# A change to a kernel

A Trainium2 kernel in raw Bass. Each change is traced through the code before it is run; then its result is given, and at the end why.

## The inputs

The reference program's inputs, by name, type and shape:

~~~text
x: float32 [16, 512, 128]
adj: float32 [16, 512, 512]
nodemask: float32 [16, 512]
L0_gnn_weight: float32 [256, 128]
L0_gnn_bias: float32 [128]
L1_gnn_weight: float32 [5, 128, 128]
L1_gnn_w_ih: float32 [384, 128]
L1_gnn_w_hh: float32 [384, 128]
L1_gnn_b_ih: float32 [384]
L1_gnn_b_hh: float32 [384]
~~~

## The kernel

This version passes the check below. Parts that the changes do not touch are left out, as marked.

~~~python
from contextlib import ExitStack
import concourse.bass as bass
from concourse import mybir
ALU = mybir.AluOpType
ACT = mybir.ActivationFunctionType
F32 = mybir.dt.float32
F32R = mybir.dt.float32r
P = 128
LAYERS = 5
LN_EPS = 1e-5
ROW_EPS = 1e-8
UNITS = ((0, 0), (1, 2), (2, 4), (0, 1), (1, 3))
SLOTS = len(UNITS)
LAST = UNITS.index((2, LAYERS - 1))
FIRST_WINDOWS = (((0, 0), None, None, None, (0, 1)),
                 ((0, 0), (1, 2), (0, 1), None, (1, 3)))
LAST_WINDOWS = (((0, 0), (1, 2), (0, 1), (2, 4), (0, 2)),
                ((2, 3), (1, 3), (2, 4), None, None),
                (None, (2, 4), None, None, None))
def units_of(batches, n):
    if 0 <= n < 2:
        return FIRST_WINDOWS[n]
    if batches - 1 <= n < batches + 2:
        return LAST_WINDOWS[n - batches + 1]
    return tuple(u if 0 <= n - u[0] < batches else None for u in UNITS)
def place(batches, batch, layer):
    for n in range(batch, batch + 3):
        if (n - batch, layer) in units_of(batches, n):
            return n, units_of(batches, n).index((n - batch, layer))
def count(batches, n, slot, layers):
    return sum(
        unit is not None and unit[1] in layers
        for m in range(0, n + 1)
        for s, unit in enumerate(units_of(batches, m))
        if m < n or s < slot
    )
class Window:
    def __init__(self, batches, first, trip=None):
        self.batches, self.first, self.trip = batches, first, trip
    def value(self, of_number):
        start = of_number(self.first)
        if self.trip is None:
            return start
        return self.trip * (of_number(self.first + 1) - start) + start
    def batch(self, back):
        return self.value(lambda n: n - back)
    def unit(self, slot):
        return units_of(self.batches, self.first)[slot]
    def unit_before(self, slot):
        if self.first == 1 and slot >= 3:
            return self.unit(2) if slot == 4 else None
        if slot == 0:
            return units_of(self.batches, self.first - 1)[SLOTS - 1]
        return self.unit(slot - 1)
    def home(self, slot):
        back, layer = self.unit(slot)
        return self.home_of(self.first - back, layer)
    def home_made(self, slot):
        back, layer = self.unit_before(slot)
        return self.home_of(self.first - (slot == 0) - back, layer + 1)
    def home_of(self, batch, layer):
        return LAYERS - 1 - layer if batch == self.batches - 1 and layer in (3, 4) else layer
    def next_turned(self, slot):
        if self.first == self.batches and slot == 2:
            return Window(self.batches, self.first + 1), 1
        if self.first == self.batches + 1:
            return None
        if self.first == 1 and slot in (2, 3):
            return (self, 4) if slot == 2 else None
        after = (self, slot + 1) if slot + 1 < SLOTS else (Window(self.batches, self.first + 1, self.trip), 0)
        unit = after[0].unit(after[1])
        return after if unit and unit[1] > 0 else None
    def end_slot(self):
        return 2 if self.batches - 1 <= self.first < self.batches + 1 else 1
    def idles(self):
        return self.first == self.batches + 1
    def prepares(self):
        return -1 <= self.first < self.batches - 1
    def finishes(self):
        return 3 <= self.first < self.batches + 3
    def ramps(self):
        return self.first < 2
    def leads(self):
        return self.first < 1
    def makes_parts(self):
        return self.prepares() and self.first > 0
    def loads(self):
        return -1 <= self.first < self.batches - 2
    def units(self, slot, layers=range(LAYERS)):
        return self.value(lambda n: count(self.batches, n, slot, layers))
    def carried(self, slot):
        return self.units(slot, range(LAYERS - 1))
    def turned(self, slot):
        return self.units(slot, range(1, LAYERS))
    def until_made(self, slot, layers=range(LAYERS)):
        def up_to(n):
            back, layer = units_of(self.batches, n)[slot]
            m, s = place(self.batches, n - back, layer - 1)
            return count(self.batches, m, s + 1, layers)
        return self.value(up_to)
    def prepared(self, each, k):
        return self.value(lambda n: each * (n + 1) + k)
    def young(self, each, k):
        return self.value(lambda n: each * n + k)
    def finished(self, each, k):
        return self.value(lambda n: each * (n - 3) + k)
    def freed(self, each=1):
        return self.value(lambda n: each * (n - 2))
    def last_layers(self):
        def up_to(n):
            m, s = place(self.batches, n - 3, LAYERS - 1)
            return count(self.batches, m, s + 1, range(LAYERS))
        return self.value(up_to)
def program(nc, x, xt, adj, adjt, mask, w0, b0, wlt, wiht, whht, gru_b, out):
    B, N, D = x.shape
    C = N // P
    G = 3
    assert D == P and N == 512 and wlt.shape[0] == LAYERS and B >= 6
    with ExitStack() as ctx:
        def sb(name, shape, dtype=F32):
            return ctx.enter_context(nc.sbuf_tensor(name, shape, dtype))
        def bank(name):
            return ctx.enter_context(nc.psum_tensor(name, [P, 512], F32))
        def sem(name):
            return ctx.enter_context(nc.semaphore(name))
# ... lines 126 to 150 left out
        RING, KEPT = 4, 4
        WARM = 11
# ... lines 153 to 155 left out
        h_hi = [sb(f"h_hi{i}", [P, N], F32R) for i in range(LAYERS)]
        h_lo = [sb(f"h_lo{i}", [P, N], F32R) for i in range(LAYERS)]
# ... lines 158 to 192 left out
        ps_b = [bank(f"ps_b{i}") for i in range(3)]
# ... lines 194 to 231 left out
        s_stats1 = sem("s_stats1")
# ... lines 233 to 241 left out
        s_h0_hi = sem("s_h0_hi")
        s_h0_lo = sem("s_h0_lo")
# ... lines 244 to 260 left out
        s_h = sem("s_h")
        s_h_hi = sem("s_h_hi")
# ... lines 263 to 271 left out
        def raw(ap):
            return ap.bitcast(F32)
        def all_windows(window, eng):
            for n in range(3):
                window(Window(B, n))
            with eng.Fori(0, B - 4) as trip:
                window(Window(B, 3, trip))
            for n in range(B - 1, B + 3):
                window(Window(B, n))
        def turned_bank(w):
            return ps_b[1] if w.leads() else ps_tok
# ... lines 283 to 286 left out
            def load_xt(b):
                sp.dma_start(xt_in[:], xt[b]).then_inc(s_xt_in, 16)
            def load_adjt(b):
                sp.dma_start(adjt_in[:], adjt[b].rearrange("(c p) m -> p c m", p=P)).then_inc(s_adjt_in, 16)
            def load_x(b):
                sp.dma_start(x_in[:], x[b].rearrange("(c p) d -> p c d", p=P)).then_inc(s_x_in, 16)
            def load_adj(b):
                sp.dma_start(adj_in[:], adj[b].rearrange("(c p) m -> p c m", p=P)).then_inc(s_adj_in, 16)
# ... lines 295 to 344 left out
        def _(pool):
# ... lines 346 to 351 left out
            def first():
                pool.wait_ge(s_whh, 1)
                nc.gpsimd.tensor_tensor(whh_lo[:], whh_t[:], raw(whh_hi[:]), ALU.subtract).then_inc(s_whh, 1)
                pool.wait_ge(s_xt_hi, 2)
                nc.gpsimd.tensor_tensor(xt_lo[:], xt_in[:], raw(xt_hi[:]), ALU.subtract).then_inc(s_xt_lo, 1)
                pool.wait_ge(s_var1, 1)
                nc.gpsimd.tensor_tensor(rstd1[:], var1[:], minus_half[:], ALU.pow).then_inc(s_rstd1, 1)
                pool.wait_ge(s_x1_lo, 1)
                for j in range(C):
                    pool.wait_ge(s_adjt_hi, C + j + 1)
                    nc.gpsimd.tensor_tensor(adjt_lo[:, j, :], second_adjt[:, j, :], raw(adjt_hi[:, j, :]),
                                            ALU.subtract).then_inc(s_adjt_lo, 1)
            def window(w):
                def adjt_lo_of(j):
                    pool.wait_ge(s_adjt_hi, w.prepared(C, j + 1))
                    nc.gpsimd.tensor_tensor(adjt_lo[:, j, :], adjt_in[:, j, :], raw(adjt_hi[:, j, :]),
                                            ALU.subtract).then_inc(s_adjt_lo, 1)
                def rstd1_of_batch():
                    pool.wait_ge(s_var1, w.prepared(1, 1))
                    nc.gpsimd.tensor_tensor(rstd1[:], var1[:], minus_half[:], ALU.pow).then_inc(s_rstd1, 1)
# ... lines 372 to 386 left out
                for slot in range(SLOTS):
# ... lines 388 to 390 left out
                    if w.prepares():
# ... lines 392 to 397 left out
                        if slot == 4 and not w.ramps():
                            pool.wait_ge(s_x1_hi, w.prepared(1, 1))
                            nc.gpsimd.tensor_tensor(tok_lo[:], x1[:].rearrange("p c d -> p (c d)"),
                                                    raw(tok_hi[:]), ALU.subtract).then_inc(s_x1_lo, 1)
                    if w.prepares() and slot == 3 and not w.leads():
                        rstd1_of_batch()
                    if w.finishes() and slot == 2 and (w.prepares() or w.idles()):
                        last_norm()
                    if w.unit_before(slot) and made < LAYERS:
                        pool.wait_ge(s_h_hi, w.carried(slot))
                        nc.gpsimd.tensor_tensor(h_lo[new][:], h[new][:], raw(h_hi[new][:]),
                                                ALU.subtract).then_inc(s_h_lo, 1)
                    if slot == 4 and w.prepares() and not w.ramps():
                        pool.wait_ge(s_h0_hi, w.prepared(1, 1))
                        nc.gpsimd.tensor_tensor(h_lo[0][:], h[0][:], raw(h_hi[0][:]),
                                                ALU.subtract).then_inc(s_h0_lo, 1)
                    if w.unit(slot):
                        pool.wait_ge(s_z, w.units(slot + 1))
                        nc.gpsimd.tensor_tensor(z_h[:], z_gate[:], h[own][:], ALU.mult).then_inc(s_zh, 1)
                    if slot == w.end_slot() and w.finishes() and not w.prepares() and not w.idles():
                        last_norm()
                    if slot == 3 and w.leads():
                        rstd1_of_batch()
            first()
            all_windows(window, pool)
        @block.scalar
        def _(act):
# ... lines 425 to 427 left out
            nc.scalar.activation(first_sigmoid[:], minus_half[:], ACT.Sigmoid)
            def evacuate(dst, src):
                return nc.scalar.activation(dst, src, ACT.Copy)
            def y_hi_of(half, made):
                act.wait_ge(s_xw, made)
                evacuate(y_hi[:, 2 * half:2 * half + 2, 0:D],
                         ps_b[half][:].rearrange("p (c k d) -> p c k d", c=2, k=2)[:, :, 1, :]).then_inc(s_y_hi, 1)
            def row_sum_of(c, of):
                nc.scalar.activation(sum_of[:, c, :], of[:, c, :], ACT.Copy,
                                     accum_out=row_sum[:, c:c + 1]).then_inc(s_row_sum, 1)
            def first():
                act.wait_ge(s_w0, 16)
                evacuate(w0_hi[:], w0_in[:]).then_inc(s_w0, 1)
                for half in range(2):
                    ts = slice(half * 2 * P, (half + 1) * 2 * P)
                    act.wait_ge(s_first_xt[half], 16)
                    evacuate(xt_hi[:, ts], xt_in[:, ts]).then_inc(s_xt_hi if half else s_first_xt_hi, 1)
                for j in range(C):
                    act.wait_ge(s_first_adjt[j], 16)
                    evacuate(adjt_hi[:, j, :], adjt_in[:, j, :]).then_inc(s_adjt_hi, 1)
                    if j < 2:
                        y_hi_of(j, j + 1)
                for c in (0, 1):
                    act.wait_ge(s_first_adj[c], 16)
                    row_sum_of(c, adj_in)
                act.wait_ge(s_nsum, 1)
                evacuate(mean_t[:], ps_b[2][:]).then_inc(s_nsum_out, 1)
                for l in range(LAYERS):
                    if l == 0:
                        act.wait_ge(s_whh_in, 16)
                        evacuate(whh_hi[:], whh_t[:]).then_inc(s_whh, 1)
                    if l == 1:
                        act.wait_ge(s_xt_in, 32)
                        evacuate(xt_hi[:], xt_in[:]).then_inc(s_xt_hi, 1)
                    act.wait_ge(s_w_prod, l + 1)
                    evacuate(wc_hi[:, l, :], product_bank[l][:, 0:G * D]).then_inc(s_wc_hi, 1)
                for c in range(C):
                    act.wait_ge(s_x1, c + 1)
                    last = evacuate(tok_hi[:, c * P:(c + 1) * P], x1[:, c, :])
                last.then_inc(s_x1_hi, 1)
                act.wait_ge(s_x1t, 1)
                evacuate(h_hi[0][:], ps_b[2][:]).then_inc(s_h0_hi, 1)
                act.wait_ge(s_second_adjt, 16)
                for j in (0, 1):
                    evacuate(adjt_hi[:, j, :], second_adjt[:, j, :]).then_inc(s_adjt_hi, 1)
                y_hi_of(0, 3)
                y_hi_of(1, 4)
            def window(w):
                def adjt_hi_of(j):
                    evacuate(adjt_hi[:, j, :], adjt_in[:, j, :]).then_inc(s_adjt_hi, 1)
                def xt_hi_of_batch():
                    act.wait_ge(s_xt_in, w.prepared(16, 16))
                    evacuate(xt_hi[:], xt_in[:]).then_inc(s_xt_hi, 1)
                def mean_t_of_batch():
                    act.wait_ge(s_nsum, w.prepared(1, 1))
                    evacuate(mean_t[:], ps_b[2][:]).then_inc(s_nsum_out, 1)
                def h0_of_batch():
                    act.wait_ge(s_x1t, w.prepared(1, 1))
                    evacuate(h[0][:], ps_b[1][:]).then_inc(s_h0, 1)
                def h0_hi_of_batch():
                    act.wait_ge(s_h0, w.prepared(1, 1))
                    evacuate(h_hi[0][:], h[0][:]).then_inc(s_h0_hi, 1)
                def agg_hi_of(slot):
                    act.wait_ge(s_agg, w.units(slot + 1))
                    evacuate(agg_hi[:], ps_tok[:]).then_inc(s_agg_hi, 1)
                def x1_hi_of_batch():
                    act.wait_ge(s_x1, w.prepared(C, C))
                    evacuate(tok_hi[:], x1[:].rearrange("p c d -> p (c d)")).then_inc(s_x1_hi, 1)
                def h0_parts_of_batch():
                    act.wait_ge(s_x1t, w.prepared(1, 1))
                    evacuate(h_hi[0][:], ps_b[1][:]).then_inc(s_h0_hi, 1)
                if w.prepares() and not w.ramps():
                    kept = act.snap(w.batch(-1) % KEPT)
                for slot in range(SLOTS):
                    made = w.unit_before(slot)[1] + 1 if w.unit_before(slot) else None
                    if w.makes_parts() and slot == 0 and w.first > 1:
                        xt_hi_of_batch()
                    if slot == 4 and w.first == 1:
                        agg_hi_of(slot)
                    if w.unit_before(slot):
                        act.wait_ge(s_npre, w.units(slot))
                        nc.scalar.activation(ps_in[:], ps_in[:], ACT.Tanh,
                                             bias=bih_cols[:, 2:3]).then_inc(s_n, 1)
                    if slot == 0 and 1 <= w.first < 3:
                        act.wait_ge(s_h0_lo, w.young(1, 1))
                        evacuate(h[0][:], ps_b[1][:]).then_inc(s_h0, 1)
                    if w.unit(slot) and not (slot == 4 and w.first == 1):
                        agg_hi_of(slot)
                    if slot == 0 and w.first == 1:
                        xt_hi_of_batch()
                    if w.prepares():
# ... lines 519 to 522 left out
                        if slot == 0 and w.first == 0:
                            for j in (2, 3):
                                evacuate(adjt_hi[:, j, :], second_adjt[:, j, :]).then_inc(s_adjt_hi, 1)
                            act.wait_ge(s_h0_lo, 1)
                            evacuate(h[0][:], ps_b[2][:]).then_inc(s_h0, 1)
                            act.wait_ge(s_second_adj, 16)
                            row_sum_of(0, second_adj)
                        if slot == 1 and w.first > 0:
                            act.wait_ge(s_adj_in, w.prepared(16, 16))
                            for c in range(C):
                                row_sum_of(c, adj_in)
                        if slot == 1 and w.leads():
                            row_sum_of(2, second_adj)
                            mean_t_of_batch()
                            row_sum_of(3, second_adj)
                        if slot == 4 and not w.ramps():
                            act.wait_ge(s_agg, w.units(slot + 1))
                            act.wait_ge(s_x1, w.prepared(C, C))
                            evacuate(tok_hi[:], x1[:].rearrange("p c d -> p (c d)")).then_inc(s_x1_hi, 1)
                            evacuate(x1_kept[:, bass.ds(kept, 1), :, :].rearrange("p o c d -> p (o c d)"),
                                     x1[:].rearrange("p c d -> p (c d)")).then_inc(s_x1_kept, 1)
                    if w.next_turned(slot):
                        v, s = w.next_turned(slot)
                        act.wait_ge(s_tok, v.turned(s + 1))
                        evacuate(tok_hi[:], turned_bank(w)[:]).then_inc(s_tok_hi, 1)
                    if w.unit_before(slot) and made < LAYERS and not w.leads():
                        act.wait_ge(s_h, w.units(slot))
                        new = w.home_made(slot)
                        evacuate(h_hi[new][:], h[new][:]).then_inc(s_h_hi, 1)
                    if slot == 3 and w.leads():
                        new = w.home_made(1)
                        evacuate(h_hi[new][:], h[new][:]).then_inc(s_h_hi, 1)
                        evacuate(x1_kept[:, 0, :, :].rearrange("p c d -> p (c d)"),
                                 x1[:].rearrange("p c d -> p (c d)")).then_inc(s_x1_kept, 1)
                    if w.makes_parts() and slot == 0:
                        y_hi_of(0, w.prepared(2, 1))
                        y_hi_of(1, w.prepared(2, 2))
                    if w.prepares() and slot == 4 and not w.ramps():
                        h0_of_batch()
                    if w.prepares() and slot == 1 and not w.leads():
                        mean_t_of_batch()
                    if w.unit(slot):
                        act.wait_ge(s_r_sum, w.units(slot + 1))
                        if w.first == 0 and slot == 0:
                            act.wait_ge(s_rz, 1)
                        if w.first > 0 or slot > 0:
                            act.wait_ge(s_rhn, w.units(slot))
                        nc.scalar.activation(r_gate[:], ps_r[:], ACT.Sigmoid, bias=rz_bias[:, 0:1]).then_inc(s_r, 1)
                    if slot == 4 and w.first == 1:
                        x1_hi_of_batch()
                    if w.prepares() and slot == 4 and not w.ramps():
                        h0_hi_of_batch()
                    if w.unit(slot):
                        act.wait_ge(s_z_sum, w.units(slot + 1))
                        if w.first > 0 or slot > 0:
                            act.wait_ge(s_h, w.units(slot))
                        nc.scalar.activation(z_gate[:], ps_z[:], ACT.Sigmoid, bias=rz_bias[:, 1:2]).then_inc(s_z, 1)
                    if slot == 4 and w.ramps():
                        if w.leads():
                            x1_hi_of_batch()
                        h0_parts_of_batch()
                    if slot == 0 and 1 <= w.first < 3:
                        evacuate(x1_kept[:, w.first % KEPT, :, :].rearrange("p c d -> p (c d)"),
                                 x1[:].rearrange("p c d -> p (c d)")).then_inc(s_x1_kept, 1)
                    if w.prepares():
                        if slot == 0 and w.first >= 1:
                            adjt_hi_of(2)
                            adjt_hi_of(3)
                        if slot == 0 and w.first == 0:
                            row_sum_of(1, second_adj)
            first()
            all_windows(window, act)
        @block.vector
        def _(dve):
            def low_part(dst, src, hi):
                return nc.vector.tensor_tensor(dst, src, raw(hi), ALU.subtract)
            def product_low(layers):
                for l in layers:
                    dve.wait_ge(s_wc_hi, l + 1)
                    low_part(wc_lo[:, l, :], product_bank[l][:, 0:G * D], wc_hi[:, l, :]).then_inc(s_wc_lo, 1)
            def parts(half):
                return ps_b[half][:].rearrange("p (c k d) -> p c k d", c=2, k=2)
            def own_of(half):
                nc.vector.tensor_tensor(own[:, 2 * half:2 * half + 2, :], parts(half)[:, :, 0, :],
                                        bias0[:].rearrange("p (o d) -> p o d", o=1).to_broadcast([P, 2, D]),
                                        ALU.add).then_inc(s_own, 1)
            def row_inverse(made):
                dve.wait_ge(s_row_sum, C * made)
                nc.vector.tensor_scalar(row_eps[:], row_sum[:], ROW_EPS, None, ALU.add).then_inc(s_rinv, 1)
            def first_edges(cs):
                for c in cs:
                    dve.wait_ge(s_first_adj[c], 16)
                    nc.vector.tensor_scalar(edges[:, 0, c, :], adj_in[:, c, :], 0.0, None,
                                            ALU.not_equal).then_inc(s_edges, 1)
            def first():
                w = Window(B, -1)
                dve.wait_ge(s_w0, 17)
                low_part(w0_lo[:], w0_in[:], w0_hi[:]).then_inc(s_w0, 1)
                dve.wait_ge(s_first_xt_hi, 1)
                low_part(xt_lo[:, 0:2 * P], xt_in[:, 0:2 * P], xt_hi[:, 0:2 * P]).then_inc(s_first_xt_lo, 1)
                dve.wait_ge(s_xt_hi, 1)
                low_part(xt_lo[:, 2 * P:N], xt_in[:, 2 * P:N], xt_hi[:, 2 * P:N]).then_inc(s_xt_lo, 1)
                for j in range(C):
                    dve.wait_ge(s_adjt_hi, j + 1)
                    low_part(adjt_lo[:, j, :], adjt_in[:, j, :], adjt_hi[:, j, :]).then_inc(s_adjt_lo, 1)
                    if j < 2:
                        dve.wait_ge(s_y_hi, j + 1)
                        low_part(y_lo[:, 2 * j:2 * j + 2, 0:D], parts(j)[:, :, 1, :],
                                 y_hi[:, 2 * j:2 * j + 2, 0:D]).then_inc(s_first_y, 1)
                dve.wait_ge(s_bias0, 16)
                own_of(0)
                for c in (2, 3):
                    dve.wait_ge(s_first_adj[c], 16)
                    nc.vector.tensor_reduce(row_sum[:, c:c + 1], adj_in[:, c, :], mybir.AxisListType.X,
                                            ALU.add).then_inc(s_row_sum, 1)
                own_of(1)
                row_inverse(1)
                dve.wait_ge(s_rinv, 1)
                nc.vector.reciprocal(row_inv[:], row_eps[:]).then_inc(s_rinv, 1)
                mean_parts(w)
                residual(w)
                stats1_of(range(C))
                dve.wait_ge(s_stats1, C)
                moments1(w)
                product_low((0,))
                first_edges((0, 1))
                norm1(w)
                first_edges((2, 3))
                dve.wait_ge(s_x1_hi, 1)
                low_part(tok_lo[:], x1[:].rearrange("p c d -> p (c d)"), tok_hi[:]).then_inc(s_x1_lo, 1)
                product_low((1,))
                dve.wait_ge(s_h0_hi, 1)
                low_part(h_lo[0][:], ps_b[2][:], h_hi[0][:]).then_inc(s_h0_lo, 1)
                product_low((2, 3, 4))
                dve.wait_ge(s_small, 2 * 16)
                nc.vector.tensor_tensor(rz_bias[:], bih_cols[:, 0:2], bhh_cols[:, 0:2], ALU.add).then_inc(s_rz, 1)
            def mean_parts(w):
                dve.wait_ge(s_nsum_tok, w.prepared(1, 1))
                dve.wait_ge(s_rinv, w.prepared(2, 2))
                for c in range(C):
                    last = nc.vector.scalar_tensor_tensor(
                        out=ps_b[0][:, c * D:(c + 1) * D], in0=ps_b[0][:, c * D:(c + 1) * D],
                        scalar=row_inv[:, c:c + 1], in1=own[:, c, :], op0=ALU.mult, op1=ALU.add)
                last.then_inc(s_mixed, 1)
            def residual(w):
                dve.wait_ge(s_x_in, w.prepared(16, 16))
                dve.wait_ge(s_mixed, w.prepared(1, 1))
                nc.vector.scalar_tensor_tensor(out=pre1[:], in0=ps_b[0][:].rearrange("p (c d) -> p c d", c=C),
                                               scalar=0.0, in1=x_in[:],
                                               op0=ALU.max, op1=ALU.add).then_inc(s_pre1, 1)
                dve.wait_ge(s_pre1, w.prepared(1, 1))
            def stats1_of(cs):
                for c in cs:
                    nc.vector.bn_stats(stats1[:, c, :], pre1[:, c, :]).then_inc(s_stats1, 1)
            def moments1(w):
                for c in range(C):
                    nc.vector.bn_aggr(mv1[:, c, :], stats1[:, c, :]).then_inc(s_mv1, 1)
                dve.wait_ge(s_mv1, w.prepared(C, C))
                nc.vector.tensor_scalar(var1[:], mv1[:, :, 1], LN_EPS, None, ALU.add).then_inc(s_var1, 1)
            def norm1(w):
                dve.wait_ge(s_rstd1, w.prepared(1, 1))
                for c in range(C):
                    nc.vector.tensor_scalar(x1[:, c, :], pre1[:, c, :], mv1[:, c, 0:1],
                                            rstd1[:, c:c + 1], ALU.subtract, ALU.mult).then_inc(s_x1, 1)
            def window(w):
                def xt_lo_of_batch():
                    dve.wait_ge(s_xt_hi, w.prepared(1, 1))
                    low_part(xt_lo[:], xt_in[:], xt_hi[:]).then_inc(s_xt_lo, 1)
                def xw_parts(half):
                    dve.wait_ge(s_y_hi, w.prepared(2, half + 1))
                    low_part(y_lo[:, 2 * half:2 * half + 2, 0:D], parts(half)[:, :, 1, :],
                             y_hi[:, 2 * half:2 * half + 2, 0:D])
                    own_of(half)
                def edges_of(cs):
                    for c in cs:
                        nc.vector.tensor_scalar(edges[:, bass.ds(ring, 1), c, :].rearrange("p o m -> p (o m)"),
                                                (adj_in if w.first > 0 else second_adj)[:, c, :], 0.0, None, ALU.not_equal).then_inc(s_edges, 1)
                def x1_lo_of_batch():
                    dve.wait_ge(s_x1_hi, w.prepared(1, 1))
                    low_part(tok_lo[:], x1[:].rearrange("p c d -> p (c d)"), tok_hi[:]).then_inc(s_x1_lo, 1)
                def new_state(slot):
                    dve.wait_ge(s_zh, w.units(slot))
                    dve.wait_ge(s_zm1n, w.units(slot))
                    nc.vector.tensor_tensor(h[w.home_made(slot)][:], z_h[:], ps_in[:], ALU.subtract).then_inc(s_h, 1)
                def pre2_of_batch():
                    dve.wait_ge(s_last, w.finished(1, 1))
                    dve.wait_ge(s_x1_kept, w.finished(1, 1))
                    if w.first < B + 2:
                        dve.wait_ge(s_cent2, w.freed())
                    b = w.batch(3)
                    for c in range(C):
                        last = nc.vector.scalar_tensor_tensor(
                            out=pre[:, c, :], in0=ps_b[1][:, c * P:(c + 1) * P],
                            scalar=mask_cols[:, bass.ds(b * C + c, 1)],
                            in1=x1_kept[:, bass.ds(kept, 1), c, :].rearrange("p o d -> p (o d)"),
                            op0=ALU.mult, op1=ALU.add)
                    last.then_inc(s_end_read, 1)
                pre, stats, mv, var = (pre1, stats1, mv1, var1) if w.first == B + 2 else (pre2, stats2, mv2, var2)
                def moments2():
                    for c in range(C):
                        nc.vector.bn_aggr(mv[:, c, :], stats[:, c, :]).then_inc(s_mv2, 1)
                    dve.wait_ge(s_mv2, w.finished(C, C))
                    nc.vector.tensor_scalar(var[:], mv[:, :, 1], LN_EPS, None, ALU.add).then_inc(s_var2, 1)
                def stats2_of(cs):
                    for c in cs:
                        nc.vector.bn_stats(stats[:, c, :], pre[:, c, :]).then_inc(s_stats2, 1)
                def stats2_of_batch():
                    dve.wait_ge(s_end_read, w.finished(1, 1))
                    stats2_of(range(C))
                    dve.wait_ge(s_stats2, w.finished(C, C))
                def normed(v, y, pre, mv, rstd):
                    dve.wait_ge(s_rstd2, v.finished(1, 1))
                    for c in range(C):
                        last = nc.vector.tensor_scalar(y[:, c, :], pre[:, c, :], mv[:, c, 0:1],
                                                       rstd[:, c:c + 1], ALU.subtract, ALU.mult)
                    last.then_inc(s_out, 1)
                if w.prepares():
                    ring = dve.snap(w.batch(-1) % RING)
                if w.finishes():
                    kept = dve.snap(w.batch(3) % KEPT)
                for slot in range(SLOTS):
                    if w.unit_before(slot):
                        dve.wait_ge(s_in_sum, w.units(slot))
                        dve.wait_ge(s_rhn, w.units(slot))
                        nc.vector.tensor_tensor(ps_in[:], ps_in[:], r_hn[:], ALU.add).then_inc(s_npre, 1)
                    if slot == 0 and 1 <= w.first < 3:
                        dve.wait_ge(s_h0_hi, w.young(1, 1))
                        low_part(h_lo[0][:], ps_b[1][:], h_hi[0][:]).then_inc(s_h0_lo, 1)
                    if w.prepares():
                        if slot == 0 and w.makes_parts() and w.first > 1:
                            xt_lo_of_batch()
                        if slot == 1 and w.makes_parts():
                            xw_parts(1)
                        if slot == 1 and w.first == 0:
                            dve.wait_ge(s_second_adj, 16)
                            edges_of((0, 1))
                        if slot == 3 and w.leads():
                            mean_parts(w)
                        if slot == 2 and not w.ramps():
                            edges_of((2,))
                        if slot == 4 and w.leads():
                            residual(w)
                        if slot == 3 and not w.ramps():
                            residual(w)
                            stats1_of((0, 1))
                        if slot == 4 and w.first == 1:
                            stats1_of((2, 3))
                            dve.wait_ge(s_stats1, w.prepared(C, C))
                            moments1(w)
                            dve.wait_ge(s_agg_hi, w.units(slot + 1))
                            low_part(agg_lo[:], ps_tok[:], agg_hi[:]).then_inc(s_agg_lo, 1)
                        if slot == 4 and not w.ramps():
                            norm1(w)
                    if slot == 2 and w.idles():
                        dve.wait_ge(s_end_read, w.finished(1, 1))
                        stats2_of((0, 1, 2))
                    if w.unit_before(slot):
                        dve.wait_ge(s_n, w.units(slot))
                        nc.vector.scalar_tensor_tensor(out=ps_in[:], in0=z_gate[:], scalar=1.0, in1=ps_in[:],
                                                       op0=ALU.subtract, op1=ALU.mult).then_inc(s_zm1n, 1)
                    if slot == 2 and w.first == 1:
                        new_state(slot)
                    if w.unit(slot) and not (slot == 4 and w.first == 1):
                        dve.wait_ge(s_agg_hi, w.units(slot + 1))
                        low_part(agg_lo[:], ps_tok[:], agg_hi[:]).then_inc(s_agg_lo, 1)
                    if slot == 1 and w.idles():
                        pre2_of_batch()
                    if slot == 4 and w.leads():
                        stats1_of(range(C))
                        dve.wait_ge(s_stats1, w.prepared(C, C))
                        moments1(w)
                        edges_of((2, 3))
                    if slot == 4 and w.ramps():
                        norm1(w)
                    if slot == 0 and w.first == 0:
                        xw_parts(0)
                        xw_parts(1)
                    if w.prepares() and slot == 3 and not w.ramps():
                        stats1_of((2, 3))
                        dve.wait_ge(s_stats1, w.prepared(C, C))
                    if w.unit_before(slot) and not (slot == 2 and w.first == 1):
                        new_state(slot)
                    if slot == 4 and w.first == 1:
                        x1_lo_of_batch()
                    if slot == 0 and w.first == 1:
                        xt_lo_of_batch()
                    if w.prepares():
                        if slot == 2 and not w.leads():
                            mean_parts(w)
                            if not w.ramps():
                                edges_of((3,))
                        if slot == 3 and not w.ramps():
                            moments1(w)
                    if slot == 1 and w.finishes() and not w.idles():
                        pre2_of_batch()
                        if slot == w.end_slot():
                            stats2_of_batch()
                    if w.prepares() and slot == 1:
                        row_inverse(w.prepared(1, 1))
                    if w.finishes() and slot == w.end_slot() and not w.idles():
                        if slot > 1:
                            stats2_of_batch()
                        moments2()
                        if w.first == B + 2:
                            v = Window(B, B + 1)
                            dve.wait_ge(s_stored, v.freed(16))
                            normed(v, y_out, pre2, mv2, rstd2)
                            normed(w, x1, pre1, mv1, rstd1)
# ... lines 831 to 834 left out
                    if w.next_turned(slot):
                        v, s = w.next_turned(slot)
                        dve.wait_ge(s_tok_hi, v.turned(s + 1))
                        low_part(tok_lo[:], turned_bank(w)[:], tok_hi[:]).then_inc(s_tok_lo, 1)
                    if w.prepares():
                        if slot == 0 and w.makes_parts():
                            xw_parts(0)
                        if slot == 1:
                            dve.wait_ge(s_rinv, w.prepared(2, 1))
                            nc.vector.reciprocal(row_inv[:], row_eps[:]).then_inc(s_rinv, 1)
                            if not w.ramps():
                                if w.first >= 3:
                                    dve.wait_ge(s_agg, w.last_layers())
                                edges_of((0, 1))
                    if slot == 2 and w.first == 1:
                        residual(w)
                    if slot == 1 and w.first == 1:
                        edges_of(range(C))
                    if w.unit(slot):
                        dve.wait_ge(s_r, w.units(slot + 1))
                        nc.vector.scalar_tensor_tensor(out=r_hn[:], in0=ps_hn[:], scalar=bhh_cols[:, 2:3],
                                                       in1=r_gate[:], op0=ALU.add, op1=ALU.mult).then_inc(s_rhn, 1)
                    if slot == 2 and w.first == 1:
                        stats1_of((0, 1))
                    if slot == 4 and w.leads():
                        x1_lo_of_batch()
            first()
            all_windows(window, dve)
        @block.tensor
        def _(pe):
            def turn(dst, src):
                return nc.tensor.transpose(dst, src, ident[:])
            def split_product(dst, lhs_hi, lhs_lo, rhs_hi, rhs_lo, start, stop):
                nc.tensor.matmul(dst, lhs_hi, rhs_hi, start=start, stop=False)
                nc.tensor.matmul(dst, lhs_hi, rhs_lo, start=False, stop=False)
                return nc.tensor.matmul(dst, lhs_lo, rhs_hi, start=False, stop=stop)
            def sums_by_tokens(made):
                pe.wait_ge(s_nsum_out, made)
                for c in range(C):
                    last = turn(ps_b[0][:, c * P:(c + 1) * P], mean_t[:, c * P:(c + 1) * P])
                last.then_inc(s_nsum_tok, 1)
            def own_products(half):
                for c in range(2):
                    ts = slice((2 * half + c) * P, (2 * half + c + 1) * P)
                    last = split_product(ps_b[half][:, c * 2 * D:(c + 1) * 2 * D], xt_hi[:, ts], xt_lo[:, ts],
                                         w0_hi[:], w0_lo[:], True, True)
                last.then_inc(s_xw, 1)
            def neighbour_sums(js, made):
                for j in js:
                    pe.wait_ge(s_adjt_lo, made + j + 1)
                    last = split_product(ps_b[2][:], y_hi[:, j, :], y_lo[:, j, :], adjt_hi[:, j, :],
                                         adjt_lo[:, j, :], j == 0, j == C - 1)
                return last
            def first():
                pe.wait_ge(s_const, 3)
                for _ in range(WARM):
                    turn(ps_z[:, 0:P], zeros[:])
                pe.wait_ge(s_w0, 18)
                pe.wait_ge(s_first_xt_lo, 1)
                own_products(0)
                pe.wait_ge(s_xt_lo, 1)
                own_products(1)
                for j in range(C):
                    pe.wait_ge(s_adjt_hi, j + 1)
                    if j in (0, 2):
                        pe.wait_ge(s_first_y, j // 2 + 1)
                    nc.tensor.matmul(ps_b[2][:], y_hi[:, j, :], adjt_hi[:, j, :], start=j == 0, stop=False)
                    nc.tensor.matmul(ps_b[2][:], y_lo[:, j, :], adjt_hi[:, j, :], start=False, stop=False)
                    pe.wait_ge(s_adjt_lo, j + 1)
                    last = nc.tensor.matmul(ps_b[2][:], y_hi[:, j, :], adjt_lo[:, j, :], start=False, stop=j == C - 1)
                last.then_inc(s_nsum, 1)
                pe.wait_ge(s_own, 1)
                sums_by_tokens(1)
                pe.wait_ge(s_weights, 2 * 16)
                for l in range(LAYERS):
                    nc.tensor.matmul(product_bank[l][:, 0:G * D], wl_t[:, l, :], wih_t[:],
                                     start=True, stop=True).then_inc(s_w_prod, 1)
                pe.wait_ge(s_own, 2)
                pe.wait_ge(s_xt_lo, 2)
                pe.wait_ge(s_pre1, 1)
                own_products(0)
                own_products(1)
                for c in range(C):
                    pe.wait_ge(s_x1, c + 1)
                    last = turn(ps_b[2][:, c * P:(c + 1) * P], x1[:, c, :])
                last.then_inc(s_x1t, 1)
            def window(w):
                def first_state():
                    pe.wait_ge(s_x1, w.prepared(C, C))
                    if w.finishes():
                        pe.wait_ge(s_end_read, w.finished(1, 1))
                    for c in range(C):
                        last = turn(ps_b[1][:, c * P:(c + 1) * P], x1[:, c, :])
                    last.then_inc(s_x1t, 1)
                def gate(dst, g, hi, lo, weights_hi, weights_lo, start, stop):
                    gs = slice(g * D, (g + 1) * D)
                    return split_product(dst[:], weights_hi[:, gs], weights_lo[:, gs], hi[:], lo[:], start, stop)
                ring = [pe.snap(w.batch(back) % RING) if w.first - back >= 0 else None for back in range(3)]
                def edges_from(c, back):
                    return edges[:, bass.ds(ring[back], 1), c, :].rearrange("p o m -> p (o m)")
                def state_products(slot):
                    layer = w.unit(slot)[1]
                    if layer == 0:
                        if w.first == 0:
                            pe.wait_ge(s_wc_lo, 2)
                            pe.wait_ge(s_whh, 2)
                        pe.wait_ge(s_h0_lo, w.young(1, 1))
                    else:
                        pe.wait_ge(s_h_lo, w.until_made(slot, range(LAYERS - 1)))
                    own = w.home(slot)
                    if w.first > 0 or slot > 0:
                        pe.wait_ge(s_rhn, w.units(slot))
                    gate(ps_hn, 2, h_hi[own], h_lo[own], whh_hi, whh_lo, True, True)
                    if w.first > 0 or slot > 0:
                        pe.wait_ge(s_z, w.units(slot))
                    else:
                        pe.wait_ge(s_wc_lo, 3)
                    gate(ps_r, 0, h_hi[own], h_lo[own], whh_hi, whh_lo, True, False)
                    if w.first == 0 and slot == 0:
                        pe.wait_ge(s_wc_lo, LAYERS)
                    gate(ps_z, 1, h_hi[own], h_lo[own], whh_hi, whh_lo, True, False)
                def last_state():
                    if w.prepares():
                        pe.wait_ge(s_own, w.prepared(2, 2))
                    pe.wait_ge(s_h, w.last_layers())
                    for c in range(C):
                        last = turn(ps_b[1][:, c * P:(c + 1) * P], h[LAYERS][:, c * P:(c + 1) * P])
                    last.then_inc(s_last, 1)
                for slot in range(SLOTS):
                    unit = w.unit(slot)
                    layer = w.unit(slot)[1] if w.unit(slot) else None
                    if unit:
                        if layer == 0:
                            if w.first == 0:
                                pe.wait_ge(s_wc_lo, 1)
                            if w.first > 0:
                                pe.wait_ge(s_edges, w.young(C, C))
                            pe.wait_ge(s_x1_hi, w.young(1, 1))
                        else:
                            pe.wait_ge(s_tok_hi if w.leads() else s_tok_lo, w.turned(slot + 1))
                        for c in range(C):
                            if w.first == 0 and slot == 0:
# ... lines 977 to 979 left out
                        if layer == 0:
                            pe.wait_ge(s_x1_lo, w.young(1, 1))
                        elif w.leads():
                            pe.wait_ge(s_tok_lo, w.turned(slot + 1))
                        for c in range(C):
# ... lines 985 to 987 left out
                    if w.prepares():
                        if slot == 1:
# ... lines 990 to 993 left out
                            neighbour_sums((0, 1), w.prepared(C, 0))
                        if slot == 2 and not w.leads():
                            sums_by_tokens(w.prepared(1, 1))
                    if slot == 1 and w.finishes() and not w.idles():
                        last_state()
                    if unit:
                        state_products(slot)
                    if slot == 1 and w.idles():
                        last_state()
                    if w.prepares() and slot == 4 and not w.ramps():
                        first_state()
                    if unit:
                        pe.wait_ge(s_agg_lo, w.units(slot + 1))
                    if w.next_turned(slot):
                        v, s = w.next_turned(slot)
                        t = v.home(s)
                        pe.wait_ge(s_h, v.until_made(s))
                        if w.leads():
                            pe.wait_ge(s_own, w.prepared(2, 2))
# ... lines 1013 to 1025 left out
                    if unit:
# ... lines 1027 to 1029 left out
                        if w.first > 0 or slot > 0:
                            pe.wait_ge(s_h, w.units(slot))
                        gate(ps_in, 2, agg_hi, agg_lo, wi_hi, wi_lo, True, True).then_inc(s_in_sum, 1)
                    if slot == 4 and w.ramps():
# ... lines 1034 to 1038 left out
def kernel(x, adj, nodemask, L0_gnn_weight, L0_gnn_bias, L1_gnn_weight, L1_gnn_w_ih, L1_gnn_w_hh, L1_gnn_b_ih,
# ... lines 1040 to 1061 left out
    for name, a in laid_out.items():
        a = _np.ascontiguousarray(a)
        arrays[f"in_{name}_dram"] = a
        args.append(nc.dram_tensor(f"in_{name}_dram", a.shape, _mybir.dt.from_np(a.dtype), kind="ExternalInput").ap())
    args.append(nc.dram_tensor("out_dram", x.shape, _mybir.dt.float32, kind="ExternalOutput").ap())
# ... lines 1067 to 1069 left out
~~~

## The check

Each version is built for the chip and then run in the instruction-level simulator with its race detector on. The run must end, and the outputs must be finite and agree with the reference within bounds. A version can fail by a data race, a semaphore race, a deadlock, NaN or inf, wrong values, a read of memory that it has not written, or a refusal by the build. The simulator fills memory that was never written with NaN and refuses most reads of bytes that still belong to an earlier tile.

## Change 1, to the kernel above

~~~diff
--- before.py
+++ after.py
@@ -545,7 +545,7 @@
                         v, s = w.next_turned(slot)
                         act.wait_ge(s_tok, v.turned(s + 1))
                         evacuate(tok_hi[:], turned_bank(w)[:]).then_inc(s_tok_hi, 1)
-                    if w.unit_before(slot) and made < LAYERS and not w.leads():
+                    if w.unit_before(slot) and made < LAYERS and not (w.leads() or slot == 4 and w.first == 1):
                         act.wait_ge(s_h, w.units(slot))
                         new = w.home_made(slot)
                         evacuate(h_hi[new][:], h[new][:]).then_inc(s_h_hi, 1)
@@ -581,6 +581,10 @@
                         if w.leads():
                             x1_hi_of_batch()
                         h0_parts_of_batch()
+                    if slot == 4 and w.first == 1:
+                        act.wait_ge(s_h, w.units(slot))
+                        new = w.home_made(slot)
+                        evacuate(h_hi[new][:], h[new][:]).then_inc(s_h_hi, 1)
                     if slot == 0 and 1 <= w.first < 3:
                         evacuate(x1_kept[:, w.first % KEPT, :, :].rearrange("p c d -> p (c d)"),
                                  x1[:].rearrange("p c d -> p (c d)")).then_inc(s_x1_kept, 1)
@@ -697,6 +701,9 @@
                     for c in cs:
                         nc.vector.tensor_scalar(edges[:, bass.ds(ring, 1), c, :].rearrange("p o m -> p (o m)"),
                                                 (adj_in if w.first > 0 else second_adj)[:, c, :], 0.0, None, ALU.not_equal).then_inc(s_edges, 1)
+                def h0_lo_of(made):
+                    dve.wait_ge(s_h0_hi, made)
+                    low_part(h_lo[0][:], ps_b[1][:], h_hi[0][:]).then_inc(s_h0_lo, 1)
                 def x1_lo_of_batch():
                     dve.wait_ge(s_x1_hi, w.prepared(1, 1))
                     low_part(tok_lo[:], x1[:].rearrange("p c d -> p (c d)"), tok_hi[:]).then_inc(s_x1_lo, 1)
@@ -745,9 +752,8 @@
                         dve.wait_ge(s_in_sum, w.units(slot))
                         dve.wait_ge(s_rhn, w.units(slot))
                         nc.vector.tensor_tensor(ps_in[:], ps_in[:], r_hn[:], ALU.add).then_inc(s_npre, 1)
-                    if slot == 0 and 1 <= w.first < 3:
-                        dve.wait_ge(s_h0_hi, w.young(1, 1))
-                        low_part(h_lo[0][:], ps_b[1][:], h_hi[0][:]).then_inc(s_h0_lo, 1)
+                    if slot == 0 and w.first == 1:
+                        h0_lo_of(w.young(1, 1))
                     if w.prepares():
                         if slot == 0 and w.makes_parts() and w.first > 1:
                             xt_lo_of_batch()
@@ -762,6 +768,9 @@
                             edges_of((2,))
                         if slot == 4 and w.leads():
                             residual(w)
+                            stats1_of(range(C))
+                            dve.wait_ge(s_stats1, w.prepared(C, C))
+                            moments1(w)
                         if slot == 3 and not w.ramps():
                             residual(w)
                             stats1_of((0, 1))
@@ -788,9 +797,6 @@
                     if slot == 1 and w.idles():
                         pre2_of_batch()
                     if slot == 4 and w.leads():
-                        stats1_of(range(C))
-                        dve.wait_ge(s_stats1, w.prepared(C, C))
-                        moments1(w)
                         edges_of((2, 3))
                     if slot == 4 and w.ramps():
                         norm1(w)
@@ -800,10 +806,8 @@
                     if w.prepares() and slot == 3 and not w.ramps():
                         stats1_of((2, 3))
                         dve.wait_ge(s_stats1, w.prepared(C, C))
-                    if w.unit_before(slot) and not (slot == 2 and w.first == 1):
+                    if w.unit_before(slot) and not (slot in (2, 4) and w.first == 1):
                         new_state(slot)
-                    if slot == 4 and w.first == 1:
-                        x1_lo_of_batch()
                     if slot == 0 and w.first == 1:
                         xt_lo_of_batch()
                     if w.prepares():
@@ -856,8 +860,11 @@
                                                        in1=r_gate[:], op0=ALU.add, op1=ALU.mult).then_inc(s_rhn, 1)
                     if slot == 2 and w.first == 1:
                         stats1_of((0, 1))
-                    if slot == 4 and w.leads():
+                    if slot == 4 and w.ramps():
                         x1_lo_of_batch()
+                    if slot == 4 and w.first == 1:
+                        h0_lo_of(w.prepared(1, 1))
+                        new_state(slot)
             first()
             all_windows(window, dve)
         @block.tensor
~~~

### Trace

1. The hunks, in the diff's order.
- ACT, h_hi copy: the conversion of `h[new]` to `h_hi[new]` (`s_h_hi`) is skipped at window 1 slot 4.
- ACT, after `h0_parts_of_batch()`: the same conversion is added there for window 1 slot 4, with its wait on `s_h`.
- DVE: a helper `h0_lo_of(made)` waits on `s_h0_hi`, reads `ps_b[1]` and `h_hi[0]`, writes `h_lo[0]`, and increments `s_h0_lo`.
- DVE slot 0: the low part of h0 remains for window 1 only, and window 2 loses it.
- DVE window 0 slot 4: `stats1_of(range(C))`, its wait and `moments1(w)` move up to directly after `residual(w)` (`stats1`, `mv1`, `var1`).
- DVE: the old place of those three is emptied, and `edges_of((2, 3))` stays.
- DVE: `new_state` leaves its usual place in window 1 slot 4, and `x1_lo_of_batch` leaves there too.
- DVE end of slot 4: `x1_lo_of_batch` runs in windows 0 and 1; window 1 then runs `h0_lo_of(w.prepared(1, 1))` and `new_state(slot)`.

2. Counts. Window 0 holds (0,0) at slot 0 and (0,1) at slot 4. Window 1 holds (0,0), (1,2), (0,1), None, (1,3). At window 1 slot 4, `w.units(4)` is 2 + 3 = 5 and `w.units(5)` is 6. `unit_before(4)` is `unit(2)` = (0,1), so `made` is 2 and the new home is `h[2]`.
The `new_state` calls are: window 0 slot 1 (`s_h` = 1), window 1 slot 0 (2), slot 1 (3), slot 2 (4, in its early place), slot 4 (5). Window 1 slot 3 has no unit before. Only the moved call can bring `s_h` to 5.

3. The moved statistics in window 0. Does `moments1` now overwrite `mv1` or `var1` before their old readers are done? Batch 0's `norm1` in `first()` waits `s_rstd1`, whose Pool instruction reads `var1`, and the `x1` writes that read `mv1` are followed by waits on `s_x1_hi`, which ACT raises after `s_x1` has reached 4. Both readers are therefore done. `residual` ends with `dve.wait_ge(s_pre1, w.prepared(1, 1))` = 2, so `bn_stats` reads finished data. The wait on `s_stats1` >= 8 precedes `bn_aggr`. Pool waits `s_var1` >= 2 at the end of window 0 slot 3, and the increment now comes sooner. This hunk closes.

4. The `s_h0_lo` counts. `first()` gives 1, window 1 slot 0 gives 2, and the end of window 1 slot 4 would give 3. Window 2 slot 0 on ACT waits `s_h0_lo >= w.young(1, 1)` = 3. The number matches, so the removal for window 2 is not itself a missing increment.

5. Does the new wait of `h0_lo_of` have a producer that can run? At window 1, `w.prepared(1, 1)` is 1 * 2 + 1 = 3, so DVE waits `s_h0_hi >= 3`. The printed increments are: `first()` on ACT (1), `h0_parts_of_batch` in window 0 slot 4 (2), `h0_parts_of_batch` in window 1 slot 4 (3). `h0_hi_of_batch` requires `not w.ramps()` and so begins in window 2. The third increment is the one in window 1 slot 4.

6. ACT's order there, after the change, is:
- `agg_hi_of(4)` and the Tanh with `s_npre >= 5`;
- nothing at the skipped `h_hi` conversion, and `next_turned(4)` is None since window 2 slot 0 has layer 0;
- the r Sigmoid, with `s_r_sum >= 6` and `s_rhn >= 5`;
- `x1_hi_of_batch()`, with `s_x1 >= 12`;
- `act.wait_ge(s_z_sum, w.units(slot + 1))`, then `act.wait_ge(s_h, w.units(slot))`, which is `s_h >= 5`, then the z Sigmoid;
- `h0_parts_of_batch()`, which raises `s_h0_hi` to 3;
- the new conversion of `h[2]` into `h_hi[2]`.
ACT therefore cannot issue the third `s_h0_hi` increment before `s_h` reaches 5. The condition `w.first > 0 or slot > 0` on the z wait is true here and the diff does not alter it.

7. DVE's order at the same place is the `ps_in` add, `stats1_of((2, 3))` and moments, `agg_lo`, the multiplication giving `s_zm1n`, `norm1`, the `r_hn` instruction with `s_r >= 6`, then `x1_lo_of_batch()`, then `h0_lo_of(3)`, then `new_state(4)`.
Does DVE reach that place? The r Sigmoid needs `s_rhn` = 5, raised by slot 2's unit, so the `r_hn` instruction can run. `x1_lo_of_batch` needs `s_x1_hi >= 3`, which ACT raises before z once `norm1` has run. DVE then stops at `dve.wait_ge(s_h0_hi, 3)`.
The instruction that raises `s_h` to 5 lies behind that wait in DVE's own stream.

8. The cycle: ACT waits for `s_h >= 5`, which DVE gives only after `s_h0_hi >= 3`; DVE waits for `s_h0_hi >= 3`, which ACT gives only after `s_h >= 5`. Could another engine break it? Only `new_state` increments `s_h` in the printed DVE code, and the `s_h0_hi` numbering of one per prepared batch leaves the third to batch 2. The Trainium skill's architecture page says that each engine has its own instruction stream and that engines synchronise only through semaphores; a wait in a stream is not stepped over by a later instruction. The former place of `new_state`, before the r part, gave `s_h` = 5 without waiting for h0.

9. A second link through PE. In slot 4, PE has `pe.wait_ge(s_h, w.units(slot))` = 5 before `gate(ps_in, ...)`, and the following `if slot == 4 and w.ramps():` block is partly left out. If the turn of `x1` for `s_x1t` stands in that block, `h0_parts_of_batch`'s wait is held too. The verdict does not need it, as step 8 rests on printed lines.

10. The remaining places. Pool in window 1 slot 4 waits `s_h_hi >= w.carried(4)`, which also needs the moved ACT conversion, and so it stops as well. The early write of `h_lo[0]` against PE's reads of batch 1 and the late write of `h[2]` are never executed.

11. Weighing. The ACT and DVE cycle in window 1 slot 4 is met on every schedule and every batch count, since window 1 is always unrolled. Everything before it, the moved statistics of window 0 included, holds in the printed lines. The forecast is a hang: ACT at the z gate's `s_h` wait, DVE at the `s_h0_hi` wait.

Verdict before the run: it deadlocks (chance of passing: 2 in 100).

### Result

The version deadlocked.

~~~text
DeadlockException: Deadlock detected!
simulate(): machine quiescent with 44 timeline(s) still parked — deadlock:
  core 0 I-1160: parked on SemWait { wait: SyncWait { sync_type: semaphore, id: 155, ant_name: Some("s_h0_hi"), wait_mode: sem_ge_imm, wait_value: Some(3), wait_reg: None }, receive_overhead_ns: 7 }
  core 0 I-210: parked on SemWait { wait: SyncWait { sync_type: semaphore, id: 175, ant_name: Some("s_h_hi"), wait_mode: sem_ge_imm, wait_value: Some(5), wait_reg: None }, receive_overhead_ns: 35 }
  core 0 I-2126: parked on SemWait { wait: SyncWait { sync_type: semaphore, id: 174, ant_name: Some("s_h"), wait_mode: sem_ge_imm, wait_value: Some(5), wait_reg: None }, receive_overhead_ns: 29 }
[cut]
~~~

## Trying a fix

Step 8 found this cycle. `s_h0_hi` at 3 is DVE's wait and `s_h_hi` at 5 is Pool's; `s_h` at 5 fits ACT's z wait or PE's. The list is cut. The repair must issue `new_state(4)` before `h0_lo_of`; swapping them keeps both late.

~~~diff
--- before.py
+++ after.py
@@ -864,6 +864,6 @@
                         x1_lo_of_batch()
                     if slot == 4 and w.first == 1:
+                        new_state(slot)
                         h0_lo_of(w.prepared(1, 1))
-                        new_state(slot)
             first()
             all_windows(window, dve)
~~~

`new_state(4)` needs `s_zh` and `s_zm1n` at 5, both raised without h0, so `s_h` reaches 5, ACT passes z, and the third `s_h0_hi` can follow. No count changes. PE's x1 turn follows its reads of `h_hi[0]` and `h_lo[0]`, so the early overwrite looks ordered. The remaining risk is a left-out PE line that waits for `s_h` before `s_r_sum`, or a race the deadlock hid; both look unlikely. Chance of passing: 88 in 100.

The patched version passed the check.

The run confirms that with `new_state(slot)` first the printed wait cycle is gone; the version was not run on a chip. The swap cures the fault and keeps every hunk, giving up only that the h0 low part is issued ahead of `new_state`. The printed lines do not settle whether "The repair must issue" holds: `h0_parts_of_batch()` ahead of the z wait would cut the cycle of step 8, but if PE's third `s_x1t` increment stands behind its own wait for `s_h` at 5, as step 9 supposes, a cycle through PE would remain. The forecast's "PE's x1 turn" guesses at left-out lines. No run tested the hunks singly.

## Why change 1 failed

A semaphore wait can be met only if the increment it needs does not itself lie behind a wait for something later in the waiting stream. This is the code's own wait cycle. A chip would hang too: the Trainium skill's page on debugging hangs lists an unsatisfiable set of semaphore waits as a cause (not run). Before the change, `new_state` stood earlier in slot 4, with no wait for the third h0 conversion ahead of it.

The trace in hindsight. The forecast was right. Step 8 decided it, on the Scalar and Vector orders set out in steps 6 and 7. Step 10's stop of Pool agrees with the message. Step 9 rested partly on the left-out `w.ramps()` block of the tensor stream; it said so, the verdict did not use it, and neither run settles it. Steps 3 and 4 found no fault in the moved statistics or the `s_h0_lo` count; the patched version keeps both and passes, which fits.

To carry over. When an instruction that raises a semaphore is moved behind a new wait in its own stream, trace back the increment that meets that wait: check that no wait before it on the other engine needs the moved instruction's own increment, directly or through a third engine.
